# A change to a kernel

A Trainium2 kernel in raw Bass. Each change is traced through the code before it is run; then its result is given, and at the end why.

## The inputs

From the reference program:

~~~python
kernel_name = 'mk_rec_standalone_d1_rec_r8_2bf238'
_drawn_inputs = setup_inputs
def setup_inputs(seed: int=0):
    np.random.seed(seed)
    _w = jnp.asarray
    def _rec_inputs():
        import jax
        import jax.numpy as jnp
        _rk = jax.random.key(seed)
        r_behavior_emb = -0.000161372 + 0.999968 * jax.random.normal(jax.random.fold_in(_rk, 1), (512, 200, 128), jnp.float32)
        r_candidate_emb = 0.00222621 + 0.99962 * jax.random.normal(jax.random.fold_in(_rk, 2), (512, 128), jnp.float32)
        return (r_behavior_emb, r_candidate_emb)
    r_behavior_emb, r_candidate_emb = _rec_inputs()
    def _L0_rec_setup():
        import jax, jax.numpy as jnp
        import numpy as np
        B, S, E = (512, 200, 128)
        ATT_H, MLP_H = (128, 256)
        def _glorot(key, shape):
            fan_in, fan_out = (shape[0], shape[1])
            lim = np.sqrt(6.0 / (fan_in + fan_out)).astype(np.float32)
            return jax.random.uniform(key, shape, jnp.float32, -lim, lim)
        key = jax.random.key(seed)
        ks = jax.random.split(key, 10)
        return {'behavior_emb': jax.random.normal(ks[0], (B, S, E), jnp.float32), 'candidate_emb': jax.random.normal(ks[1], (B, E), jnp.float32), 'fc1_w': _glorot(ks[2], (2 * E, ATT_H)), 'fc1_b': jnp.zeros((ATT_H,), jnp.float32), 'fc2_w': _glorot(ks[3], (ATT_H, 1)), 'fc2_b': jnp.zeros((1,), jnp.float32), 'mlp1_w': _glorot(ks[4], (2 * E, MLP_H)), 'mlp1_b': jnp.zeros((MLP_H,), jnp.float32), 'mlp2_w': _glorot(ks[5], (MLP_H, 1)), 'mlp2_b': jnp.zeros((1,), jnp.float32)}
    _L0_rec_all = _L0_rec_setup()
    _L0_rec_in = {k: v for k, v in _L0_rec_all.items() if k in ('fc1_w', 'fc1_b', 'fc2_w', 'fc2_b', 'mlp1_w', 'mlp1_b', 'mlp2_w', 'mlp2_b')}
    del _L0_rec_all
    return {'r_behavior_emb': r_behavior_emb, 'r_candidate_emb': r_candidate_emb, 'L0_rec_fc1_w': _L0_rec_in['fc1_w'], 'L0_rec_fc1_b': _L0_rec_in['fc1_b'], 'L0_rec_fc2_w': _L0_rec_in['fc2_w'], 'L0_rec_fc2_b': _L0_rec_in['fc2_b'], 'L0_rec_mlp1_w': _L0_rec_in['mlp1_w'], 'L0_rec_mlp1_b': _L0_rec_in['mlp1_b'], 'L0_rec_mlp2_w': _L0_rec_in['mlp2_w'], 'L0_rec_mlp2_b': _L0_rec_in['mlp2_b']}
def setup_inputs(seed=0):
    import zlib
    import numpy as np
    out = dict(_drawn_inputs(seed))
    spreads = {'L0_rec_fc1_b': (0.0, 0.8), 'L0_rec_mlp1_b': (0.0, 0.1)}
    factors = {}
    for name, (base, spread) in spreads.items():
        noise = np.random.default_rng([zlib.crc32(name.encode()), seed]).standard_normal(out[name].shape)
        drawn = base * np.exp(spread * noise) if base else spread * noise
        out[name] = jnp.asarray(drawn.astype(out[name].dtype))
    for name, factor in factors.items():
        out[name] = (out[name] * factor).astype(out[name].dtype)
    return out
~~~

## The kernel

This version passes the check below.

~~~python
from contextlib import ExitStack
import concourse.bass as bass
from concourse import mybir
F32 = mybir.dt.float32
F32R = mybir.dt.float32r
ALU = mybir.AluOpType
ACT = mybir.ActivationFunctionType
AX = mybir.AxisListType
P = 128
PARTS = 8
ROWS = P // PARTS
Q = 32
GROUPS = P // Q
HALF = GROUPS // 2
EACH = Q // PARTS
TILES = 25
WIDTH = TILES * Q
BANK = 512
RUN = 5
RUNS = TILES // RUN
X_BUFS = 4
XT_BUFS = 4
Z_BUFS = 3
Z_SHORT = (6, 14)
PHASE_AT = 1
WARM_UP = 9
TAIL = 4
WEIGHT_COLS = {"w_b": P, "b1": 1, "f2": 1, "b2": 1}
FIRST_COLS = {"ident": P, "w_c": P}
MASK_COLS = {"row_mask": 3 * ROWS, "fold": Q, "row_first": ROWS, "own_row": EACH, "same_row": P}
LATER_COLS = {"w_mlp": 4 * P, "b_mlp": 2, "w_out": 2, "b_out": 1}
def rotation(n, short):
    count = X_BUFS * GROUPS
    slots = list(range(n))
    for g in range(n, 2 * count):
        by_age = sorted(range(n), key=lambda b: max(i for i, used in enumerate(slots) if used == b))
        slots.append(by_age[1 if g % count in short else 0])
    assert slots[:count] == slots[count:]
    used = [next(d for d in range(1, count) if slots[count + g - d] == slots[g]) for g in range(count)]
    return slots[:count], used
Z_SLOTS, Z_BACK = rotation(Z_BUFS, Z_SHORT)
def attention_pooling_kernel(nc, behavior, behavior_t, candidate, weights_1, first, masks, later, out):
    B, S, E = behavior.shape
    H = P
    assert E == P and S == PARTS * TILES
    CHUNKS = B // ROWS
    NB = B // P
    assert CHUNKS % X_BUFS == 0 and X_BUFS == XT_BUFS == GROUPS == 4
    PART_CHUNKS = [(0, CHUNKS - TAIL), (CHUNKS - TAIL, CHUNKS)]
    CAND_PARTS = [(0, 1), (1, NB)]
    behavior_v = behavior.rearrange("(c r) (a t) e -> c (r a) (t e)", r=ROWS, a=PARTS)
    with ExitStack() as ctx:
        def sb(name, shape, dt=F32):
            return ctx.enter_context(nc.sbuf_tensor(name, shape, dt))
        def sem(name):
            return ctx.enter_context(nc.semaphore(name))
        x = [sb(f"x{i}", [P, TILES * E]) for i in range(X_BUFS)]
        xt = [sb(f"xt{i}", [P, GROUPS, WIDTH]) for i in range(XT_BUFS)]
        xh = [sb(f"xh{i}", [P, WIDTH], F32R) for i in range(GROUPS)]
        xl = [sb(f"xl{i}", [P, WIDTH], F32R) for i in range(GROUPS)]
        hidden = [sb(f"hidden{i}", [P, GROUPS, TILES, Q]) for i in range(2)]
        scores = [sb(f"scores{i}", [P, RUN * Q]) for i in range(2)]
        part_max = sb("part_max", [P, Q])
        part_max_t = sb("part_max_t", [P, Q])
        row_max_t = sb("row_max_t", [P, EACH])
        row_max = sb("row_max", [P, Q])
        exp_bias = [sb(f"exp_bias{i}", [P, 1]) for i in range(2)]
        weights = [sb(f"weights{i}", [P, TILES]) for i in range(2)]
        weights_by_row = [sb(f"weights_by_row{i}", [P, TILES, 2 * ROWS]) for i in range(2)]
        weight_sums = sb("weight_sums", [P, CHUNKS])
        pooled4 = sb("pooled4", [P, P])
        pooled_t = sb("pooled_t", [P, B])
        cand = sb("cand", [P, NB, E])
        cand_t = sb("cand_t", [P, B])
        weights_1_sb = sb("weights_1_sb", [P, sum(WEIGHT_COLS.values())])
        first_sb = sb("first_sb", [P, sum(FIRST_COLS.values())])
        masks_sb = sb("masks_sb", [P, sum(MASK_COLS.values())])
        later_sb = sb("later_sb", [P, sum(LATER_COLS.values())])
        def part_of(tile, cols, name):
            names = list(cols)
            at = sum(cols[n] for n in names[:names.index(name)])
            return tile[:, at:at + cols[name]]
        w_b, b1, f2, b2 = (part_of(weights_1_sb, WEIGHT_COLS, n) for n in WEIGHT_COLS)
        ident, w_c = (part_of(first_sb, FIRST_COLS, n) for n in FIRST_COLS)
        row_mask, fold, row_first, own_row, same_row = (part_of(masks_sb, MASK_COLS, n) for n in MASK_COLS)
        w_mlp, b_mlp, w_out, b_out = (part_of(later_sb, LATER_COLS, n) for n in LATER_COLS)
        w_mlp = w_mlp.rearrange("p (n h) -> p n h", n=2)
        pair_half = [slice(0, ROWS), slice(ROWS, 2 * ROWS)]
        row_mask = row_mask[:, ROWS:2 * ROWS]
        w_hi = sb("w_hi", [P, H], F32R)
        w_lo = sb("w_lo", [P, H], F32R)
        zeros = sb("zeros", [P, Q])
        f2_col = sb("f2_col", [P, Q])
        ones = sb("ones", [P, P])
        neg_bias = sb("neg_bias", [P, B])
        bias = sb("bias", [P, B])
        neg_f2 = sb("neg_f2", [P, 1])
        bias_f2 = sb("bias_f2", [P, B])
        shift_sel = sb("shift_sel", [P, CHUNKS, EACH])
        shift = sb("shift", [P, CHUNKS])
        inv_sums = sb("inv_sums", [P, CHUNKS])
        inv_sel = sb("inv_sel", [P, CHUNKS, ROWS])
        pooled_n = sb("pooled_n", [P, B])
        z_all = sb("z_all", [P, 2, B])
        logit = sb("logit", [P, 2, B // GROUPS])
        quarter = [(b - a) * ROWS // GROUPS for a, b in PART_CHUNKS]
        z_ps = [ctx.enter_context(nc.psum_tensor(f"z_ps{i}", [P, 2 * BANK], F32)) for i in range(Z_BUFS)]
        s_ps = ctx.enter_context(nc.psum_tensor("s_ps", [P, BANK], F32))
        u_ps = ctx.enter_context(nc.psum_tensor("u_ps", [P, BANK], F32))
        end_z = [z_ps[Z_SLOTS[(X_BUFS - 1) * GROUPS + g]] for g in (1, 2, 3)]
        assert len({Z_SLOTS[(X_BUFS - 1) * GROUPS + g] for g in (1, 2, 3)}) == 3
        mlp_ps = [[end_z[0][:, 0:BANK], end_z[0][:, BANK:2 * BANK]], [s_ps[:, :], u_ps[:, :]]]
        inverse_ps = [end_z[1][:, 0:BANK], end_z[1][:, BANK:2 * BANK]]
        last_pair_ps = end_z[2][:, 0:BANK]
        logit_ps = [end_z[2][:, BANK:2 * BANK], inverse_ps[0]]
        xt_piece = [sem(f"xt_piece{i}") for i in range(GROUPS - 1)]
        xt_loaded = [sem(f"xt_loaded{i}") for i in range(XT_BUFS)]
        x_loaded = [sem(f"x_loaded{i}") for i in range(X_BUFS)]
        xt_half = sem("xt_half")
        weights_1_loaded = sem("weights_1_loaded")
        first_loaded = sem("first_loaded")
        masks_loaded = sem("masks_loaded")
        cand_loaded = [sem(f"cand_loaded{i}") for i in range(2)]
        later_loaded = sem("later_loaded")
        ones_made = sem("ones_made")
        f2_col_made = sem("f2_col_made")
        part_max_cleared = sem("part_max_cleared")
        w_hi_made = sem("w_hi_made")
        w_lo_made = sem("w_lo_made")
        cand_t_done = sem("cand_t_done")
        cand_t_copied = sem("cand_t_copied")
        bias_done = sem("bias_done")
        setup_step = sem("setup_step")
        neg_f2_made = sem("neg_f2_made")
        bias_f2_made = sem("bias_f2_made")
        bias_made = sem("bias_made")
        shift_done = sem("shift_done")
        shift_step = sem("shift_step")
        xh_made = sem("xh_made")
        xl_made = sem("xl_made")
        z_done = sem("z_done")
        hidden_made = sem("hidden_made")
        relu_made = sem("relu_made")
        scores_done = sem("scores_done")
        softmax_step = sem("softmax_step")
        weights_made = sem("weights_made")
        rows_cleared = sem("rows_cleared")
        masked = sem("masked")
        last_masked = sem("last_masked")
        warm = sem("warm")
        pooled_done = sem("pooled_done")
        pooled4_copied = sem("pooled4_copied")
        pooled_t_done = sem("pooled_t_done")
        u_free = sem("u_free")
        mlp_step = [sem(f"mlp_step{i}") for i in range(2)]
        row_sums_done = sem("row_sums_done")
        inv_done = sem("inv_done")
        z_all_done = sem("z_all_done")
        z_all_relu = sem("z_all_relu")
        logit_done = sem("logit_done")
        logit_made = sem("logit_made")
        stored = sem("stored")
        SOFTMAX_STEPS = 6
        FIRST = 3
        LAST = CHUNKS - 1
        LAST_RUN = 13
        def periods(body):
            def run(eng):
                for c in range(FIRST):
                    body(c, c % X_BUFS, c)
                with eng.Fori(0, (CHUNKS - FIRST - 1) // X_BUFS) as turn:
                    for j in range(FIRST, FIRST + X_BUFS):
                        body(turn * X_BUFS + j, j % X_BUFS, FIRST)
                body(LAST, LAST % X_BUFS, LAST)
            return run
        def loads(c, q):
            return (c + (X_BUFS - q)) * (16 // X_BUFS)
        def z_view(q, g):
            return z_ps[Z_SLOTS[q * GROUPS + g]]
        def score_runs(buf):
            return scores[buf][:, :].rearrange("p (t r) -> p r t", r=Q)[:, 0:RUNS, :]
        block = ctx.enter_context(nc.Block())
        @block.sync
        def _(sp):
            candidate_v = candidate.rearrange("(n p) e -> p n e", p=P)
            arrivals = [*xt_piece, xt_loaded[0]]
            for g, arrived in enumerate(arrivals):
                sp.dma_start(xt[0][:, g, :], behavior_t[0, :, g, :]).then_inc(arrived, 16)
                if g == 0:
                    sp.dma_start(cand[:, 0:1, :], candidate_v[:, 0:1, :]).then_inc(cand_loaded[0], 16)
                if g == 1:
                    sp.dma_start(masks_sb[:, :], masks).then_inc(masks_loaded, 16)
            sp.dma_start(cand[:, 1:, :], candidate_v[:, 1:, :]).then_inc(cand_loaded[1], 16)
            for half, arrived in enumerate([xt_half, xt_loaded[1]]):
                mine = slice(2 * half, 2 * half + 2)
                sp.dma_start(xt[1][:, mine, :], behavior_t[1, :, mine, :]).then_inc(arrived, 16)
            def load_transposed(c, buf):
                if buf is None:
                    buf = c
                elif isinstance(c, int) and c == XT_BUFS:
                    sp.wait_ge(z_done, GROUPS)
                else:
                    sp.wait_ge(xl_made, (c - XT_BUFS) * GROUPS)
                sp.dma_start(xt[buf][:, :, :], behavior_t[c, :, :, :]).then_inc(xt_loaded[buf], 16)
            def load(c, buf):
                if buf is None:
                    buf = c
                else:
                    sp.wait_ge(pooled_done, c + (1 - X_BUFS))
                sp.dma_start(x[buf][:, :], behavior_v[c, :, :]).then_inc(x_loaded[buf], 16)
            for c in range(2, X_BUFS):
                load_transposed(c, None)
                load(c - 2, None)
            sp.dma_start(later_sb[:, :], later).then_inc(later_loaded, 16)
            for c in range(X_BUFS, 2 * X_BUFS):
                load_transposed(c, c - X_BUFS)
                load(c - 2, None if c - 2 < X_BUFS else c - 2 - X_BUFS)
            with sp.Fori(0, CHUNKS // X_BUFS - 2) as turn:
                for j in range(X_BUFS):
                    c = turn * X_BUFS + (2 * X_BUFS + j)
                    load_transposed(c, j)
                    load(c - 2, (j + 2) % X_BUFS)
            load(LAST - 1, X_BUFS - 2)
            load(LAST, X_BUFS - 1)
            for part, (a, b) in enumerate(PART_CHUNKS):
                sp.wait_ge(logit_made, part + 1)
                sp.dma_start(out[a * ROWS:b * ROWS].rearrange("(g n) -> g n", g=GROUPS),
                             logit[0:P:Q, part, 0:quarter[part]]).then_inc(stored, 16)
            sp.wait_ge(stored, 2 * 16)
        @block.gpsimd
        def _(pool):
            nc.gpsimd.memset(ones[:, :], 1.0).then_inc(ones_made, 1)
            for buf in range(2):
                nc.gpsimd.memset(weights_by_row[buf][:, :, :], 0.0).then_inc(rows_cleared, 1)
            pool.wait_ge(rows_cleared, 2)
            pool.wait_ge(masks_loaded, 16)
            def mask_weights(c, buf, early):
                pool.wait_ge(weights_made, c + 1)
                if not early:
                    pool.wait_ge(pooled_done, c - 1)
                nc.gpsimd.tensor_tensor(
                    weights_by_row[buf][:, :, pair_half[buf]],
                    weights[buf][:, :].unsqueeze(2).to_broadcast([P, TILES, ROWS]),
                    row_mask.unsqueeze(1).to_broadcast([P, TILES, ROWS]), ALU.mult).then_inc(masked, 1)
            for c in range(3):
                mask_weights(c, c % 2, c < 2)
            with pool.Fori(0, (CHUNKS - 4) // 2) as turn:
                for j in range(3, 5):
                    mask_weights(turn * 2 + j, j % 2, False)
        @block.scalar
        def _(act):
            act.dma_start(weights_1_sb[:, :], weights_1).then_inc(weights_1_loaded, 16)
            act.dma_start(first_sb[:, :], first).then_inc(first_loaded, 16)
            act.wait_ge(setup_step, 1)
            nc.scalar.copy(part_max[:, :], zeros[:, :]).then_inc(part_max_cleared, 1)
            act.wait_ge(weights_1_loaded, 16)
            nc.scalar.copy(w_hi[:, :], w_b).then_inc(w_hi_made, 1)
            nc.scalar.mul(neg_f2[:, :], f2, -1.0).then_inc(neg_f2_made, 1)
            def copy_candidates(part):
                a, b = CAND_PARTS[part]
                act.wait_ge(cand_t_done, part + 1)
                nc.scalar.copy(cand_t[:, a * P:b * P], s_ps[:, a * P:b * P]).then_inc(cand_t_copied, 1)
            def high_half(c, q, g, loaded, early):
                if loaded is not None:
                    act.wait_ge(loaded[0], loaded[1])
                if not early:
                    act.wait_ge(z_done, c * GROUPS + (g + 1 - GROUPS))
                nc.scalar.copy(xh[g][:, :], xt[q][:, g, :]).then_inc(xh_made, 1)
            def exponents(c, buf, early):
                act.wait_ge(softmax_step, c * SOFTMAX_STEPS + SOFTMAX_STEPS)
                if not early:
                    act.wait_ge(masked, c - 1)
                nc.scalar.activation(weights[buf][:, :].rearrange("p (r t) -> p r t", t=RUN), score_runs(buf), ACT.Exp,
                                     bias=exp_bias[buf][:, :],
                                     accum_out=weight_sums[:, bass.ds(c, 1)]).then_inc(weights_made, 1)
            def copy_pooled4(c, bank):
                act.wait_ge(pooled_done, c + 1)
                nc.scalar.copy(pooled4[:, :], bank[:, 0:P]).then_inc(pooled4_copied, 2)
            def copy_pooled_t(c, bank):
                act.wait_ge(pooled_t_done, c + 1)
                nc.scalar.copy(pooled_t[:, bass.ds((c - 1) * ROWS, 2 * ROWS)],
                               bank[:, P:P + 2 * ROWS]).then_inc(u_free, 2)
            def bias_times_f2(part):
                a, b = (n * P for n in CAND_PARTS[part])
                act.wait_ge(setup_step, part + 2)
                act.wait_ge(neg_f2_made, 1)
                nc.scalar.mul(bias_f2[:, a:b], neg_bias[:, a:b], neg_f2[:, :]).then_inc(bias_f2_made, 1)
            def positive_bias(part):
                a, b = (n * P for n in CAND_PARTS[part])
                act.wait_ge(setup_step, part + 2)
                nc.scalar.mul(bias[:, a:b], neg_bias[:, a:b], -1.0).then_inc(bias_made, 1)
            def biased_relu(c, q, g, phase):
                act.wait_ge(z_done, c * GROUPS + (g + 1))
                if phase <= 1 and g == 1:
                    act.wait_ge(bias_made, phase + 1)
                if phase >= 2 and g == 1:
                    act.wait_ge(scores_done, c - 1)
                z = z_view(q, g)[:, 0:WIDTH].rearrange("p (t r) -> p t r", r=Q)
                for b in range(EACH):
                    mine = slice(b * PARTS, (b + 1) * PARTS)
                    op = nc.scalar.activation(hidden[q % 2][:, g, :, mine], z[:, :, mine], ACT.Relu,
                                              bias=bias[:, bass.ds(c * ROWS + g * EACH + b, 1)])
                op.then_inc(relu_made, 1)
            def relu(part, m):
                a, b = PART_CHUNKS[part]
                act.wait_ge(z_all_done, 2 * part + m + 1)
                nc.scalar.activation(z_all[:, m, a * ROWS:b * ROWS], mlp_ps[part][m][:, 0:(b - a) * ROWS], ACT.Relu,
                                     bias=b_mlp[:, m:m + 1]).then_inc(z_all_relu, 1)
            copy_candidates(0)
            def period(c, q, phase):
                nq = (q + 1) % X_BUFS
                def next_half(g):
                    if phase == 0:
                        high_half(1, 1, g, {0: (xt_half, 16), 2: (xt_loaded[1], 16)}.get(g), True)
                    elif phase != LAST:
                        arrived = (xt_loaded[nq], loads(c + 1, nq)) if g == 0 else None
                        high_half(c + 1, nq, g, arrived, False)
                if phase == 0:
                    bias_times_f2(0)
                    positive_bias(0)
                    biased_relu(c, q, 1, phase)
                    next_half(0)
                    copy_candidates(1)
                    next_half(1)
                    biased_relu(c, q, 3, phase)
                    next_half(2)
                    next_half(3)
                    return
                flush = phase >= 2 and (q - 2) % 2 == 1
                if phase == 1:
                    bias_times_f2(1)
                    positive_bias(1)
                    biased_relu(c, q, 1, phase)
                    next_half(0)
                else:
                    next_half(0)
                    biased_relu(c, q, 1, phase)
                next_half(1)
                if flush:
                    copy_pooled4(c - 2, u_ps)
                exponents(c - 1, (q + 1) % 2, phase <= 2)
                next_half(2)
                biased_relu(c, q, 3, phase)
                if flush:
                    copy_pooled_t(c - 2, u_ps)
                next_half(3)
            periods(period)(act)
            exponents(LAST, LAST % 2, False)
            copy_pooled4(LAST, last_pair_ps)
            copy_pooled_t(LAST, last_pair_ps)
            relu(0, 0)
            relu(0, 1)
            relu(1, 0)
            relu(1, 1)
        @block.vector
        def _(dve):
            nc.vector.memset(zeros[:, :], 0.0).then_inc(setup_step, 1)
            dve.wait_ge(weights_1_loaded, 16)
            dve.wait_ge(setup_step, 1)
            nc.vector.tensor_copy(f2_col[:, RUNS:Q], zeros[:, RUNS:Q]).then_inc(f2_col_made, 1)
            nc.vector.tensor_copy(f2_col[:, 0:RUNS], f2.to_broadcast([P, RUNS])).then_inc(f2_col_made, 1)
            dve.wait_ge(w_hi_made, 1)
            nc.vector.tensor_tensor(w_lo[:, :], w_b, w_hi[:, :].bitcast(F32), ALU.subtract).then_inc(w_lo_made, 1)
            def negative_bias(part):
                a, b = (n * P for n in CAND_PARTS[part])
                dve.wait_ge(bias_done, part + 1)
                nc.vector.tensor_scalar(neg_bias[:, a:b], u_ps[:, a:b], b1, -1.0,
                                        ALU.add, ALU.mult).then_inc(setup_step, 1)
            def shifts(part):
                a, b = (n * P // ROWS for n in CAND_PARTS[part])
                dve.wait_ge(shift_done, part + 1)
                if part == 0:
                    dve.wait_ge(masks_loaded, 16)
                nc.vector.tensor_tensor(shift_sel[:, a:b, :],
                                        u_ps[:, a * EACH:b * EACH].rearrange("p (c r) -> p c r", r=EACH),
                                        own_row.unsqueeze(1).to_broadcast([P, b - a, EACH]),
                                        ALU.mult).then_inc(shift_step, 1)
                dve.wait_ge(shift_step, 3 * part + 1)
                nc.vector.reduce_sum(shift[:, a:b], shift_sel[:, a:b, :], axis=AX.X).then_inc(shift_step, 1)
                dve.wait_ge(shift_step, 3 * part + 2)
                nc.vector.tensor_scalar(shift[:, a:b], shift[:, a:b], b2, None, ALU.add).then_inc(shift_step, 1)
            def low_half(c, q, g):
                dve.wait_ge(xh_made, c * GROUPS + (g + 1 - GROUPS))
                nc.vector.tensor_tensor(xl[g][:, :], xt[q][:, g, :], xh[g][:, :].bitcast(F32),
                                        ALU.subtract).then_inc(xl_made, 1)
            def biased_max(c, q, g, early):
                dve.wait_ge(z_done, c * GROUPS + (g + 1))
                if g == 0 and not early:
                    dve.wait_ge(scores_done, c - 1)
                z = z_view(q, g)[:, 0:WIDTH].rearrange("p (t b s) -> p t b s", b=EACH, s=PARTS)
                nb = neg_bias[:, bass.ds(c * ROWS + g * EACH, EACH)].unsqueeze(1).unsqueeze(3)
                nc.vector.tensor_tensor(
                    hidden[q % 2][:, g, :, :].rearrange("p t (b s) -> p t b s", s=PARTS), z,
                    nb.to_broadcast([P, TILES, EACH, PARTS]), ALU.max).then_inc(hidden_made, 1)
            def softmax(c, buf, step, early):
                done = c * SOFTMAX_STEPS + step
                if step == 0:
                    dve.wait_ge(scores_done, c + 1)
                    if not early:
                        dve.wait_ge(weights_made, c - 1)
                    op = nc.vector.transpose(scores[buf][:, :], s_ps[:, 0:RUN * Q])
                else:
                    dve.wait_ge(softmax_step, done)
                if step == 1:
                    if early:
                        dve.wait_ge(part_max_cleared, 1)
                    op = nc.vector.tensor_reduce(part_max[:, 0:1], score_runs(buf), axis=AX.XY, op=ALU.max)
                if step == 2:
                    op = nc.vector.transpose(part_max_t[:, :], part_max[:, :])
                if step == 3:
                    op = nc.vector.tensor_reduce(row_max_t[:, :],
                                                 part_max_t[:, :].rearrange("p (b s) -> p b s", s=PARTS),
                                                 axis=AX.X, op=ALU.max)
                if step == 4:
                    op = nc.vector.transpose(row_max[:, :].rearrange("p (b s) -> p b s", s=PARTS),
                                             row_max_t[:, :].unsqueeze(2).to_broadcast([P, EACH, PARTS]))
                if step == 5:
                    own = shift[:, bass.ds(c, 1)]
                    op = nc.vector.scalar_tensor_tensor(exp_bias[buf][:, :], row_max[:, 0:1], own, own,
                                                        ALU.add, ALU.subtract, reverse1=True)
                op.then_inc(softmax_step, 1)
            def inverses(part, step):
                a, b = PART_CHUNKS[part]
                row_sums = inverse_ps[part]
                if step == 1:
                    dve.wait_ge(row_sums_done, part + 1)
                    op = nc.vector.reciprocal(inv_sums[:, a:b], row_sums[:, 0:b - a])
                if step == 2:
                    dve.wait_ge(mlp_step[part], 1)
                    op = nc.vector.tensor_tensor(
                        inv_sel[:, a:b, :], inv_sums[:, a:b].unsqueeze(2).to_broadcast([P, b - a, ROWS]),
                        row_first.unsqueeze(1).to_broadcast([P, b - a, ROWS]), ALU.mult)
                op.then_inc(mlp_step[part], 1)
            def normalise(part):
                a, b = PART_CHUNKS[part]
                inv = inverse_ps[part]
                dve.wait_ge(inv_done, part + 1)
                dve.wait_ge(u_free, b)
                nc.vector.tensor_tensor(pooled_n[:, a * ROWS:b * ROWS], inv[:, 0:(b - a) * ROWS],
                                        pooled_t[:, a * ROWS:b * ROWS], ALU.mult).then_inc(mlp_step[part], 1)
            negative_bias(0)
            dve.wait_ge(setup_step, 2)
            def period(c, q, phase):
                nq = (q + 1) % X_BUFS
                if phase == 0:
                    biased_max(c, q, 0, True)
                    shifts(0)
                    biased_max(c, q, 2, True)
                    low_half(c + 1, nq, 0)
                    low_half(c + 1, nq, 1)
                    negative_bias(1)
                    low_half(c + 1, nq, 2)
                    return
                if phase == 1:
                    dve.wait_ge(setup_step, 3)
                    dve.wait_ge(shift_step, 3)
                if phase == 2:
                    dve.wait_ge(shift_step, 6)
                biased_max(c, q, 0, phase < 2)
                low_half(c, q, 3)
                if phase != LAST:
                    low_half(c + 1, nq, 0)
                for n in range(SOFTMAX_STEPS):
                    softmax(c - 1, (q + 1) % 2, n, phase <= 2)
                if phase != LAST:
                    low_half(c + 1, nq, 1)
                biased_max(c, q, 2, phase < 2)
                if phase == 1:
                    shifts(1)
                if phase != LAST:
                    low_half(c + 1, nq, 2)
            periods(period)(dve)
            for n in range(SOFTMAX_STEPS):
                softmax(LAST, LAST % 2, n, False)
            inverses(0, 1)
            inverses(0, 2)
            def mask_last(run):
                a, b = [0, LAST_RUN, TILES][run:run + 2]
                buf = LAST % 2
                if run == 0:
                    dve.wait_ge(weights_made, LAST + 1)
                    dve.wait_ge(pooled_done, LAST - 1)
                nc.vector.tensor_tensor(
                    weights_by_row[buf][:, a:b, pair_half[buf]],
                    weights[buf][:, a:b].unsqueeze(2).to_broadcast([P, b - a, ROWS]),
                    row_mask.unsqueeze(1).to_broadcast([P, b - a, ROWS]), ALU.mult).then_inc(last_masked, 1)
            mask_last(0)
            mask_last(1)
            normalise(0)
            inverses(1, 1)
            inverses(1, 2)
            normalise(1)
            for part in range(2):
                dve.wait_ge(logit_done, part + 1)
                nc.vector.tensor_scalar(logit[:, part, 0:quarter[part]], logit_ps[part][:, 0:quarter[part]], b_out, None,
                                        ALU.add).then_inc(logit_made, 1)
        @block.tensor
        def _(pe):
            def banks_read(c, g):
                pe.wait_ge(relu_made if g % 2 else hidden_made, c * HALF + (g // 2 + 1))
            def products(c, q, g, early):
                z = z_view(q, g)
                halves = [(0, BANK), (BANK, WIDTH)]
                if not early:
                    banks_read(c, g - Z_BACK[q * GROUPS + g])
                if isinstance(c, int) and c == 0:
                    pe.wait_ge([*xt_piece, xt_loaded[0]][g], 16)
                    for a, b in halves:
                        op = nc.tensor.matmul(z[:, a:b], w_b, xt[q][:, g, a:b], start=True, stop=True)
                    op.then_inc(z_done, 1)
                    return
                pe.wait_ge(xh_made, c * GROUPS + (g + 1 - GROUPS))
                for a, b in halves:
                    nc.tensor.matmul(z[:, a:b], w_hi[:, :], xh[g][:, a:b], start=True, stop=False)
                    nc.tensor.matmul(z[:, a:b], w_lo[:, :], xh[g][:, a:b], start=False, stop=False)
                pe.wait_ge(xl_made, c * GROUPS + (g + 1 - GROUPS))
                for a, b in halves:
                    op = nc.tensor.matmul(z[:, a:b], w_hi[:, :], xl[g][:, a:b], start=False, stop=True)
                op.then_inc(z_done, 1)
            def score(c, buf, early):
                if early:
                    pe.wait_ge(f2_col_made, 2)
                pe.wait_ge(hidden_made, c * HALF + HALF)
                pe.wait_ge(relu_made, c * HALF + HALF)
                if not early:
                    pe.wait_ge(softmax_step, c * SOFTMAX_STEPS - (SOFTMAX_STEPS - 1))
                for r in reversed(range(RUNS)):
                    rows = Q if r == RUNS - 1 else r + 1
                    for g in range(GROUPS):
                        op = nc.tensor.matmul(
                            s_ps[g * Q:g * Q + rows, 0:RUN * Q].rearrange("p (t s) -> p t s", s=Q),
                            f2_col[:, 0:rows], hidden[buf][:, g, r * RUN:(r + 1) * RUN, :],
                            start=True, stop=True, tile_position=(0, g * Q))
                op.then_inc(scores_done, 1)
            def sum_tiles(c, q, bank, a, b):
                buf = q % 2
                for t in range(a, b):
                    g = t % GROUPS
                    op = nc.tensor.matmul(bank[g * Q:(g + 1) * Q, 0:P], weights_by_row[buf][:, t, :],
                                          x[q][:, t * E:(t + 1) * E], start=buf == 0 and t < GROUPS,
                                          stop=buf == 1 and t >= TILES - GROUPS, tile_position=(0, g * Q))
                return op
            def weighted_sum(c, q, early):
                pe.wait_ge(x_loaded[q], loads(c, q))
                pe.wait_ge(masked, c + 1)
                if early:
                    pe.wait_ge(shift_step, 4)
                elif q % 2 == 0:
                    pe.wait_ge(u_free, c)
                sum_tiles(c, q, u_ps, 0, TILES).then_inc(pooled_done, 1)
            def weighted_sum_alone(c):
                q = c % X_BUFS
                pe.wait_ge(x_loaded[q], loads(c, q))
                if q % 2 == 0:
                    pe.wait_ge(masked, c + 1)
                    pe.wait_ge(relu_made, CHUNKS * HALF)
                    sum_tiles(c, q, last_pair_ps, 0, TILES).then_inc(pooled_done, 1)
                else:
                    pe.wait_ge(last_masked, 1)
                    sum_tiles(c, q, last_pair_ps, 0, LAST_RUN)
                    pe.wait_ge(last_masked, 2)
                    sum_tiles(c, q, last_pair_ps, LAST_RUN, TILES).then_inc(pooled_done, 1)
            def transpose_sums(c, bank):
                pe.wait_ge(pooled4_copied, c + 1)
                nc.tensor.matmul(bank[:, P:P + 2 * ROWS], pooled4[:, :], fold, start=True,
                                 stop=True).then_inc(pooled_t_done, 2)
            def shift_sums(part):
                a, b = (n * P for n in CAND_PARTS[part])
                pe.wait_ge(bias_f2_made, part + 1)
                for g in range(GROUPS):
                    op = nc.tensor.matmul(
                        u_ps[g * Q:(g + 1) * Q, a // GROUPS:b // GROUPS].rearrange("p (c r) -> p c r", r=EACH),
                        ones[:, 0:Q],
                        bias_f2[:, a:b].rearrange("p (c r) -> p c r", r=ROWS)[:, :, g * EACH:(g + 1) * EACH],
                        start=True, stop=True, tile_position=(0, g * Q))
                op.then_inc(shift_done, 1)
            def row_sums(part):
                a, b = PART_CHUNKS[part]
                pe.wait_ge(weights_made, b)
                nc.tensor.matmul(inverse_ps[part][:, 0:b - a], same_row, weight_sums[:, a:b],
                                 start=True, stop=True).then_inc(row_sums_done, 1)
            def spread_inverses(part):
                a, b = PART_CHUNKS[part]
                pe.wait_ge(mlp_step[part], 2)
                nc.tensor.matmul(inverse_ps[part][:, 0:(b - a) * ROWS], ones[:, :],
                                 inv_sel[:, a:b, :].rearrange("p c r -> p (c r)"),
                                 start=True, stop=True).then_inc(inv_done, 1)
            def mlp_candidates(part, m):
                a, b = (n * ROWS for n in PART_CHUNKS[part])
                if part == 0 and m == 0:
                    pe.wait_ge(later_loaded, 16)
                    pe.wait_ge(relu_made, LAST * HALF + 1)
                if part == 1 and m == 0:
                    pe.wait_ge(softmax_step, LAST * SOFTMAX_STEPS + 1)
                if part == 1 and m == 1:
                    pe.wait_ge(u_free, LAST - 1)
                nc.tensor.matmul(mlp_ps[part][m][:, 0:b - a], w_mlp[:, 1, m * P:(m + 1) * P], cand_t[:, a:b],
                                 start=True, stop=False)
            def mlp_pooled(part, m):
                a, b = (n * ROWS for n in PART_CHUNKS[part])
                pe.wait_ge(mlp_step[part], 3)
                nc.tensor.matmul(mlp_ps[part][m][:, 0:b - a], w_mlp[:, 0, m * P:(m + 1) * P], pooled_n[:, a:b],
                                 start=False, stop=True).then_inc(z_all_done, 1)
            def logits(part):
                for m in range(2):
                    pe.wait_ge(z_all_relu, 2 * part + m + 1)
                    for g in range(GROUPS):
                        op = nc.tensor.matmul(logit_ps[part][g * Q:g * Q + 1, 0:quarter[part]], w_out[:, m:m + 1],
                                              z_all[:, m, bass.ds(PART_CHUNKS[part][0] * ROWS + g * quarter[part],
                                                                  quarter[part])],
                                              start=(m == 0), stop=(m == 1), tile_position=(0, g * Q))
                op.then_inc(logit_done, 1)
            def transpose_candidates(part):
                a, b = CAND_PARTS[part]
                pe.wait_ge(cand_loaded[part], 16)
                for n in range(a, b):
                    op = nc.tensor.transpose(s_ps[:, n * P:(n + 1) * P], cand[:, n, :], ident)
                op.then_inc(cand_t_done, 1)
            def bias_products(part):
                a, b = (n * P for n in CAND_PARTS[part])
                pe.wait_ge(cand_t_copied, part + 1)
                if part > 0:
                    pe.wait_ge(shift_step, 1)
                nc.tensor.matmul(u_ps[:, a:b], w_c, cand_t[:, a:b], start=True, stop=True).then_inc(bias_done, 1)
            pe.wait_ge(ones_made, 1)
            for n in range(WARM_UP):
                op = nc.tensor.matmul(z_ps[0][:, 0:P], ones[:, :], ones[:, :], start=True, stop=True)
            op.then_inc(warm, 1)
            pe.wait_ge(weights_1_loaded, 16)
            def period(c, q, phase):
                for g in range(GROUPS):
                    products(c, q, g, phase == 0 and g < Z_BUFS)
                    if phase == 0 and g == 0:
                        pe.wait_ge(first_loaded, 16)
                        transpose_candidates(0)
                        bias_products(0)
                    if phase == 0 and g == 1:
                        shift_sums(0)
                    if phase == 0 and g == 2:
                        transpose_candidates(1)
                    if phase == 0 and g == 3:
                        bias_products(1)
                        pe.wait_ge(w_lo_made, 1)
                        pe.wait_ge(masks_loaded, 16)
                    if g == PHASE_AT and phase >= 1:
                        score(c - 1, (q + 1) % 2, phase == 1)
                    if g == PHASE_AT and phase >= 2:
                        weighted_sum(c - 2, (q + 2) % X_BUFS, phase == 2)
                    if phase == 1 and g == 2:
                        shift_sums(1)
                    if g == GROUPS - 1 and phase >= 2 and (q - 2) % 2 == 1:
                        transpose_sums(c - 2, u_ps)
            periods(period)(pe)
            score(LAST, LAST % 2, False)
            row_sums(0)
            mlp_candidates(0, 0)
            mlp_candidates(0, 1)
            weighted_sum_alone(LAST - 1)
            weighted_sum_alone(LAST)
            spread_inverses(0)
            row_sums(1)
            transpose_sums(LAST, last_pair_ps)
            mlp_candidates(1, 0)
            mlp_candidates(1, 1)
            spread_inverses(1)
            mlp_pooled(0, 0)
            mlp_pooled(0, 1)
            for m in range(2):
                mlp_pooled(1, m)
            logits(0)
            logits(1)
def layout_constants():
    import numpy as np
    p = np.arange(P)[:, None]
    rows = np.arange(ROWS)[None, :]
    row_mask = p // PARTS == rows
    zeros = np.zeros_like(row_mask)
    each = [p == p.T, np.concatenate([zeros, row_mask, zeros], axis=1), p % Q == np.arange(Q)[None, :],
            row_mask & (p % PARTS == 0), (p // Q % 2 == 0) & (p % Q // PARTS == np.arange(EACH)[None, :]),
            p // PARTS == p.T // PARTS]
    return [m.astype(np.float32) for m in each]
def transposed_chunks(x):
    B, S, E = x.shape
    x = x.reshape(B // ROWS, GROUPS, EACH, PARTS, TILES, E)
    return x.transpose(0, 5, 1, 4, 2, 3).reshape(B // ROWS, E, GROUPS, WIDTH)
def kernel(r_behavior_emb, r_candidate_emb, L0_rec_fc1_w, L0_rec_fc1_b, L0_rec_fc2_w, L0_rec_fc2_b,
           L0_rec_mlp1_w, L0_rec_mlp1_b, L0_rec_mlp2_w, L0_rec_mlp2_b):
    import numpy as np
    import concourse.bacc as bacc
    from concourse.bass_utils import run_bass_kernel_spmd
    def column(v):
        v = np.asarray(v).reshape(-1)
        return np.broadcast_to(v, (P, 1)) if v.size == 1 else v.reshape(-1, P).T
    fc1_w, mlp1_w = np.asarray(L0_rec_fc1_w), np.asarray(L0_rec_mlp1_w)
    ident, *masks = layout_constants()
    weights_1 = np.concatenate([fc1_w[:P], column(L0_rec_fc1_b), column(L0_rec_fc2_w), column(L0_rec_fc2_b)], axis=1)
    first = np.concatenate([ident, fc1_w[P:]], axis=1)
    masks = np.concatenate(masks, axis=1)
    later = np.concatenate([mlp1_w[:P], mlp1_w[P:], column(L0_rec_mlp1_b), column(L0_rec_mlp2_w),
                            column(L0_rec_mlp2_b)], axis=1)
    arrays = {"behavior": r_behavior_emb, "behavior_t": transposed_chunks(np.asarray(r_behavior_emb)),
              "candidate": r_candidate_emb, "weights_1": weights_1, "first": first, "masks": masks,
              "later": later}
    arrays = {f"in_{name}": np.ascontiguousarray(a) for name, a in arrays.items()}
    nc = bacc.Bacc("TRN2", target_bir_lowering=False, num_devices=1)
    args = [nc.dram_tensor(name, a.shape, mybir.dt.from_np(a.dtype), kind="ExternalInput").ap()
            for name, a in arrays.items()]
    args.append(nc.dram_tensor("out_logit", (r_behavior_emb.shape[0],), F32, kind="ExternalOutput").ap())
    attention_pooling_kernel(nc, *args)
    r = run_bass_kernel_spmd(nc, [arrays], core_ids=[0])
    return r.results[0]["out_logit"]
~~~

## The check

Each version is built for the chip and then run in the instruction-level simulator with its race detector on. The run must end, and the outputs must be finite and agree with the reference within bounds. A version can fail by a data race, a semaphore race, a deadlock, NaN or inf, wrong values, a read of memory that it has not written, or a refusal by the build. The simulator fills memory that was never written with NaN and refuses most reads of bytes that still belong to an earlier tile.

## Change 1, to the kernel above

~~~diff
--- before.py
+++ after.py
@@ -151,7 +151,7 @@
         pooled_done = sem("pooled_done")
         pooled4_copied = sem("pooled4_copied")
         pooled_t_done = sem("pooled_t_done")
-        u_free = sem("u_free")
+        s_free = sem("s_free")
         mlp_step = [sem(f"mlp_step{i}") for i in range(2)]
         row_sums_done = sem("row_sums_done")
         inv_done = sem("inv_done")
@@ -164,6 +164,7 @@
         FIRST = 3
         LAST = CHUNKS - 1
         LAST_RUN = 13
+        SUMS_AT = RUN * Q
         def periods(body):
             def run(eng):
                 for c in range(FIRST):
@@ -259,7 +260,7 @@
             def copy_candidates(part):
                 a, b = CAND_PARTS[part]
                 act.wait_ge(cand_t_done, part + 1)
-                nc.scalar.copy(cand_t[:, a * P:b * P], s_ps[:, a * P:b * P]).then_inc(cand_t_copied, 1)
+                nc.scalar.copy(cand_t[:, a * P:b * P], s_ps[:, a * P:b * P]).then_inc([cand_t_copied, s_free][part], [1, 2][part])
             def high_half(c, q, g, loaded, early):
                 if loaded is not None:
                     act.wait_ge(loaded[0], loaded[1])
@@ -276,10 +277,9 @@
             def copy_pooled4(c, bank):
                 act.wait_ge(pooled_done, c + 1)
                 nc.scalar.copy(pooled4[:, :], bank[:, 0:P]).then_inc(pooled4_copied, 2)
-            def copy_pooled_t(c, bank):
+            def copy_pooled_t(c, summed):
                 act.wait_ge(pooled_t_done, c + 1)
-                nc.scalar.copy(pooled_t[:, bass.ds((c - 1) * ROWS, 2 * ROWS)],
-                               bank[:, P:P + 2 * ROWS]).then_inc(u_free, 2)
+                nc.scalar.copy(pooled_t[:, bass.ds((c - 1) * ROWS, 2 * ROWS)], summed).then_inc(s_free, 2)
             def bias_times_f2(part):
                 a, b = (n * P for n in CAND_PARTS[part])
                 act.wait_ge(setup_step, part + 2)
@@ -338,16 +338,17 @@
                 next_half(1)
                 if flush:
                     copy_pooled4(c - 2, u_ps)
+                elif phase >= FIRST:
+                    copy_pooled_t(c - 3, s_ps[:, SUMS_AT:SUMS_AT + 2 * ROWS])
                 exponents(c - 1, (q + 1) % 2, phase <= 2)
                 next_half(2)
                 biased_relu(c, q, 3, phase)
-                if flush:
-                    copy_pooled_t(c - 2, u_ps)
                 next_half(3)
             periods(period)(act)
+            copy_pooled_t(LAST - 2, s_ps[:, SUMS_AT:SUMS_AT + 2 * ROWS])
             exponents(LAST, LAST % 2, False)
             copy_pooled4(LAST, last_pair_ps)
-            copy_pooled_t(LAST, last_pair_ps)
+            copy_pooled_t(LAST, last_pair_ps[:, P:P + 2 * ROWS])
             relu(0, 0)
             relu(0, 1)
             relu(1, 0)
@@ -435,7 +436,7 @@
                 a, b = PART_CHUNKS[part]
                 inv = inverse_ps[part]
                 dve.wait_ge(inv_done, part + 1)
-                dve.wait_ge(u_free, b)
+                dve.wait_ge(s_free, b + 2)
                 nc.vector.tensor_tensor(pooled_n[:, a * ROWS:b * ROWS], inv[:, 0:(b - a) * ROWS],
                                         pooled_t[:, a * ROWS:b * ROWS], ALU.mult).then_inc(mlp_step[part], 1)
             negative_bias(0)
@@ -524,6 +525,8 @@
                 pe.wait_ge(relu_made, c * HALF + HALF)
                 if not early:
                     pe.wait_ge(softmax_step, c * SOFTMAX_STEPS - (SOFTMAX_STEPS - 1))
+                    if buf == 0:
+                        pe.wait_ge(s_free, c)
                 for r in reversed(range(RUNS)):
                     rows = Q if r == RUNS - 1 else r + 1
                     for g in range(GROUPS):
@@ -546,7 +549,7 @@
                 if early:
                     pe.wait_ge(shift_step, 4)
                 elif q % 2 == 0:
-                    pe.wait_ge(u_free, c)
+                    pe.wait_ge(pooled4_copied, c)
                 sum_tiles(c, q, u_ps, 0, TILES).then_inc(pooled_done, 1)
             def weighted_sum_alone(c):
                 q = c % X_BUFS
@@ -560,9 +563,9 @@
                     sum_tiles(c, q, last_pair_ps, 0, LAST_RUN)
                     pe.wait_ge(last_masked, 2)
                     sum_tiles(c, q, last_pair_ps, LAST_RUN, TILES).then_inc(pooled_done, 1)
-            def transpose_sums(c, bank):
+            def transpose_sums(c, summed):
                 pe.wait_ge(pooled4_copied, c + 1)
-                nc.tensor.matmul(bank[:, P:P + 2 * ROWS], pooled4[:, :], fold, start=True,
+                nc.tensor.matmul(summed, pooled4[:, :], fold, start=True,
                                  stop=True).then_inc(pooled_t_done, 2)
             def shift_sums(part):
                 a, b = (n * P for n in CAND_PARTS[part])
@@ -592,8 +595,8 @@
                     pe.wait_ge(relu_made, LAST * HALF + 1)
                 if part == 1 and m == 0:
                     pe.wait_ge(softmax_step, LAST * SOFTMAX_STEPS + 1)
-                if part == 1 and m == 1:
-                    pe.wait_ge(u_free, LAST - 1)
+                if part == 1 and m == 0:
+                    pe.wait_ge(s_free, LAST + 1)
                 nc.tensor.matmul(mlp_ps[part][m][:, 0:b - a], w_mlp[:, 1, m * P:(m + 1) * P], cand_t[:, a:b],
                                  start=True, stop=False)
             def mlp_pooled(part, m):
@@ -618,7 +621,7 @@
                 op.then_inc(cand_t_done, 1)
             def bias_products(part):
                 a, b = (n * P for n in CAND_PARTS[part])
-                pe.wait_ge(cand_t_copied, part + 1)
+                pe.wait_ge([cand_t_copied, s_free][part], [1, 2][part])
                 if part > 0:
                     pe.wait_ge(shift_step, 1)
                 nc.tensor.matmul(u_ps[:, a:b], w_c, cand_t[:, a:b], start=True, stop=True).then_inc(bias_done, 1)
@@ -642,15 +645,18 @@
                         bias_products(1)
                         pe.wait_ge(w_lo_made, 1)
                         pe.wait_ge(masks_loaded, 16)
+                    if g == PHASE_AT and phase >= FIRST and q % 2 == 0:
+                        pe.wait_ge(softmax_step, c * SOFTMAX_STEPS - (2 * SOFTMAX_STEPS - 1))
+                        transpose_sums(c - 3, s_ps[:, SUMS_AT:SUMS_AT + 2 * ROWS])
                     if g == PHASE_AT and phase >= 1:
                         score(c - 1, (q + 1) % 2, phase == 1)
                     if g == PHASE_AT and phase >= 2:
                         weighted_sum(c - 2, (q + 2) % X_BUFS, phase == 2)
                     if phase == 1 and g == 2:
                         shift_sums(1)
-                    if g == GROUPS - 1 and phase >= 2 and (q - 2) % 2 == 1:
-                        transpose_sums(c - 2, u_ps)
             periods(period)(pe)
+            pe.wait_ge(softmax_step, (LAST - 1) * SOFTMAX_STEPS + 1)
+            transpose_sums(LAST - 2, s_ps[:, SUMS_AT:SUMS_AT + 2 * ROWS])
             score(LAST, LAST % 2, False)
             row_sums(0)
             mlp_candidates(0, 0)
@@ -659,7 +665,7 @@
             weighted_sum_alone(LAST)
             spread_inverses(0)
             row_sums(1)
-            transpose_sums(LAST, last_pair_ps)
+            transpose_sums(LAST, last_pair_ps[:, P:P + 2 * ROWS])
             mlp_candidates(1, 0)
             mlp_candidates(1, 1)
             spread_inverses(1)
~~~

### Trace

1. The hunks in order.
 - `u_free` becomes `s_free`.
 - `SUMS_AT = RUN * Q` = 160 is new.
 - `copy_candidates(1)` now raises `s_free` by 2.
 - `copy_pooled_t` takes a PSUM view and raises `s_free` by 2.
 - On ScalarE, the copy moves from the flush period (odd c) to the next even period, before `exponents`, and reads `s_ps[:, 160:192]`. One more copy, for LAST - 2, follows the loop.
 - `normalise` waits on `s_free >= b + 2`.
 - `score` gains `s_free >= c` for `buf == 0`.
 - `weighted_sum` waits on `pooled4_copied >= c`.
 - `transpose_sums` takes a view.
 - `mlp_candidates(1, 0)` waits `s_free >= LAST + 1`, and the `(1, 1)` wait goes.
 - `bias_products(1)` waits `s_free >= 2`.
 - On TensorE, the transpose moves to even periods, at g = 1 before `score`, behind a `softmax_step` wait. One more follows the loop, and the tail call passes `last_pair_ps`.

2. Sizes. CHUNKS = 512/16 = 32, LAST = 31. The loop makes (32 - 4)/4 = 7 turns, c = 3..30. `s_ps` is [128, 512] fp32, one 2 KiB bank. Scores use columns 0:160 and the sums 160:192, so the columns are disjoint and in bounds, but the bank is one. The copy is PSUM to SBUF on ScalarE and the transpose is a matmul into PSUM; both are legal.

3. Semaphore counts. `s_free` is 2 after the candidates; pair c = 1 gives 4, 3 gives 6, 27 gives 30, 29 gives 32 and 31 gives 34, so it is c + 3. `normalise(0)` has b = 28 and waits for 30, pair 27: its columns end at 448, correct. `normalise(1)` waits for 34, pair 31. `mlp_candidates(1, 0)` waits for 32, pair 29, the last user of the sums columns. `bias_products(1)` waits for 2. All increments come from ScalarE in its program order, and each wait names one threshold.

4. Could the moved transpose or copy hang? First trip: in period 3 (q = 3) `flush` holds and `copy_pooled4(1)` sets `pooled4_copied` to 2. In period 4 (q = 0) TensorE waits `softmax_step >= 4*6 - 11 = 13`, the first step of softmax(2), which VectorE runs in period 3. It then waits `pooled4_copied >= 2` and transposes. ScalarE in period 4 needs `z_done` for product (4, 1), already issued, and then `pooled_t_done >= 2`. Middle trip p = 16: softmax 85, `pooled4_copied` 14, `pooled_t_done` 14. After the loop: softmax 30*6 + 1 = 181, `pooled4_copied` 30 from period 31, copy(29). `score(4)` in period 5 waits `s_free >= 4`, given by ScalarE's period 4. `score(2)` waits 2, long since met. `score(30)` waits 30, given by copy(27) in period 30. No cycle.

5. Is `pooled4` or `u_ps` overwritten early? `weighted_sum(4)` runs in period 6 and waits `pooled4_copied >= 4`, which `copy_pooled4(3)` gives in period 5. `u_ps` now holds no transposed sums, so nothing else there needs the removed wait. `copy_pooled4(3)` follows on ScalarE after `copy_pooled_t(1)`, which waited `pooled_t_done >= 2`, so the transpose has finished reading `pooled4`. `mlp_candidates(1, 1)` in `u_ps` comes after `transpose_sums(29)` waited `pooled4_copied >= 30`, the last `u_ps` read. These hold.

6. Is the transpose's write ordered with the other users of the `s_ps` bank? Before it, the last TensorE write is score(p - 2), and the VectorE read of it is closed by `softmax_step >= 6p - 11`. Its own `start=True` clears written-bits across the bank, but every score matmul is a complete `start=True, stop=True` product, so no partial sum is lost.

7. Is the ScalarE read of the sums ordered with TensorE's next write to that bank? In period p even, TensorE issues the transpose and straight after it `score(c - 1, (q + 1) % 2, ...)`, with buffer 1. The new guard is `if buf == 0: pe.wait_ge(s_free, c)`, so this score does not take it. Its waits for p = 4 are `hidden_made >= 8`, `relu_made >= 8` and `softmax_step >= 13`. The two made-counts concern chunk 3, and `relu_made` 8 came before ScalarE reached period 4. None of them follows `copy_pooled_t(1)`. Only score(4) in period 5 waits for that copy.

8. From the ScalarE side: `copy_pooled_t(1, ...)` waits only `pooled_t_done >= 2`, raised by the transpose. `biased_relu(4, 0, 1)` before it waits `scores_done >= 3`, meaning scores 0..2, not score(3). So ScalarE may read `s_ps[:, 160:192]` on all four quadrants while score(3)'s twenty matmuls write `s_ps[:, 0:160]` on them. The Trainium skill's PSUM page says that two engines on one bank and quadrant collide even at disjoint columns, without arbitration, and asks for a semaphore guard by bank.

9. Is there a further pair? VectorE's softmax(3) step 0 reads `s_ps[:, 0:160]` after `scores_done >= 4`. That wait does not cover ScalarE's copy, and the copy does not wait for that read. The same page counts a ScalarE read against a VectorE read as a collision too. The pattern repeats in every even period 4..30, and after the loop with copy(29) against `score(LAST)`, whose buffer is 1 and again lacks the guard.

10. Does timing close it? ScalarE reaches the copy after `next_half(1)`, an 800-element copy begun when product (p, 1) is done. TensorE begins the score at about that same point. The copy may start only after the transpose, with the score queued directly behind, so overlap is likely, and no wait excludes it. By contrast, the earlier layout made TensorE wait `u_free` before touching `u_ps` again.

11. Weighing. Counts, bounds, values and progress all hold, since columns are disjoint. The only fault is the unordered same-bank access of ScalarE against TensorE, and against VectorE, first met in period 4. The forecast is a PSUM bank conflict reported as a data race. The remaining doubt is whether the detector counts disjoint columns of one bank.

Verdict before the run: it fails with a data race (chance of passing: 25 in 100).

### Result

The version failed with a data race.

~~~text
PsumBankConflict: PSUM bank conflict (core 0): Activation READ(s_ps) and the earlier PE WRITE(s_ps) both use PSUM bank 6, partitions 0-31, and nothing orders them: the earlier instruction is PE instruction #243 and engine Activation is only synchronized with PE instructions through #226.
Prior Instruction I-1540 :  PE Matmult out=[dt.float32@s_ps_set:[[512, 1], [1, 160]]] in=[dt.float32@hidden1_set:[[3200, 128], [1, 160]], dt.float32@f2_col_set:[[32, 128], [1, 1]]] start_tensor_calc=True stop_tensor_calc=True tile_size=(128, 32) tile_position=(0, 0) 
Current Instruction I-449 : ACT TensorCopy out=[dt.float32@pooled_t_set:R[Activation_tmp_454][[512, 128], [1, 32]]] in=[dt.float32@s_ps_set+160:[[512, 128], [1, 32]]]  update:S[s_free]+=2
~~~

## Trying a fix

Steps 7 and 8 found it: the Matmult from `hidden1` into `s_ps` (PE #243) is a buffer 1 score, and the Activation read at `s_ps+160` knows PE only through #226. Scores of both buffers must wait for the latest copy, step 9's `score(LAST)` included.

~~~diff
--- before.py
+++ after.py
@@ -526,6 +526,5 @@
                 if not early:
                     pe.wait_ge(softmax_step, c * SOFTMAX_STEPS - (SOFTMAX_STEPS - 1))
-                    if buf == 0:
-                        pe.wait_ge(s_free, c)
+                    pe.wait_ge(s_free, c + buf)
                 for r in reversed(range(RUNS)):
                     rows = Q if r == RUNS - 1 else r + 1
~~~

Score(3) now waits for 4, raised by copy(1), and score(31) for 32, raised by copy(29). VectorE reads only after the score, so that pair is ordered too. Score(1) needs only the candidates' 2. The new risk is a deadlock, but ScalarE reaches each copy after needing only products (p, 0), (p, 1) and scores through p - 2, all issued before the wait. A second hidden conflict is the smaller doubt. Chance of passing: 91 in 100.

The patched version passed the check.

The run confirms that the one changed wait clears the race; the patched version was not run on a chip. It cures the fault, giving up the overlap of the copy with the buffer 1 score. The forecast's "only products (p, 0), (p, 1)" fails for copy(29): ScalarE first needs product (31, 3) and, through `exponents(30)`, score(30), all issued before the wait. For buffer 0 the wait is now redundant.

## Why change 1 failed

The deciding rule is in the Trainium skill's PSUM page: two engines on one bank and quadrant collide even at disjoint columns. A chip would be harmed if the accesses overlap: PSUM_COLLISION and wrong read data (not run).

Before the change the sums lay in `u_ps`, and `u_free` made TensorE wait for their copy before the next even `weighted_sum`, and before `mlp_candidates(1, 1)` in the tail.

The trace in hindsight. Steps 7 and 8 decided it. The run settles step 11's doubt: the detector does count disjoint columns.

Recounted, the thresholds 13, 85, 181, 30 and 32 hold. Step 10 is false in "begun when product (p, 1) is done": `biased_relu(c, q, 1, phase)`, four activations, waits for that product and is queued before `next_half(1)`. Its "overlap is likely" was a guess; the check needs only the missing order.

Step 9's VectorE read of `s_ps` against the ScalarE copy is unordered in the failing code too. In the patched version the same wait orders it: softmax(3) step 0 follows score(3), which follows copy(1).

To carry over. When a PSUM result moves into spare columns of a bank that other engines use, check that every access by another engine to the same bank and quadrant is ordered before or after the new read, directly or through other waits, for both buffer parities and in the tail; disjoint columns are not enough.
